# A change to a kernel

A Trainium2 kernel in raw Bass. Each change is traced through the code before it is run; then its result is given, and at the end why.

## The inputs

From the reference program:

~~~python
kernel_name = 'mk_audio_tower_d1_tok_audfeat1024_r4_31e672'
~~~

The reference program's inputs, by name, type and shape:

~~~text
x: float32 [32, 375, 80]
L0_tok_W1: float32 [640, 256]
L0_tok_b1: float32 [256]
L0_tok_W2: float32 [256, 256]
L0_tok_b2: float32 [256]
L0_tok_gamma: float32 [256]
L0_tok_beta: float32 [256]
L0_attn_kernel: float32 [3, 16, 256, 64]
L0_attn_WO: float32 [1, 1024, 256]
L0_ffn_shared_up: float32 [1, 256, 1024]
L0_ffn_shared_down: float32 [1, 1024, 256]
L0_ffn_routed_up: float32 [8, 256, 1024]
L0_ffn_routed_down: float32 [8, 1024, 256]
L0_ffn_router_w: float32 [256, 8]
~~~

## The kernel

This version passes the check below. Parts that the changes do not touch are left out, as marked.

~~~python
from contextlib import ExitStack
import concourse.bass as bass
from concourse import mybir
ALU = mybir.AluOpType
ACT = mybir.ActivationFunctionType
F32 = mybir.dt.float32
F32R = mybir.dt.float32r
I32 = mybir.dt.int32
U32 = mybir.dt.uint32
AX = mybir.AxisListType.X
P = 128
EPS = 1e-5
HI, LO = 0, 1
PASSES = ((HI, HI), (HI, LO), (LO, HI))
class Chain:
    def __init__(self, eng, sem, start=0):
        self.eng, self.sem, self.start, self.n = eng, sem, start, 0
    def then(self, ins):
        self.n += 1
        ins.then_inc(self.sem, 1)
        self.eng.wait_ge(self.sem, self.start + self.n)
def ge(eng, s, value):
    if not (isinstance(value, int) and value <= 0):
        eng.wait_ge(s, value)
ROOT_STEPS = 14
def seed(eng, y, v):
    return eng.tensor_scalar(y.bitcast(I32), v.bitcast(I32), 1, 0x7fffffff, ALU.logical_shift_right, ALU.bitwise_xor)
# ... lines 28 to 39 left out
def audio_tower_kernel(nc, x, W1, b1, W2, b2, gamma, beta, qkv_w, WO, sh_up, sh_down, rt_up, rt_down, router_w, out):
    B, L, D = x.shape
    STRIDE, FRAMES = 4, 8
    KF = STRIDE * D
    SL = 1 + (L + STRIDE - (L - FRAMES) % STRIDE - FRAMES) // STRIDE
    FG = SL + 1
    TP = SL
    HD = W2.shape[1]
    MC = HD // P
    GB = 4
    NG = B // GB
    N = GB * TP
    R = 124
    C = N // R
    NC = NG * C
    PITCH = C * P
    assert C * R == N and W2.shape[1] == 2 * P
    _, H, _, DH = qkv_w.shape
    NJ = H // 2
    SCALE = 1.0 / (DH * DH * H)
    F = sh_up.shape[2]
    FC = F // P
    E = rt_up.shape[0]
    ET = 256
    MAXT = -(-B * SL // ET)
    CAP = MAXT * ET
    ln_out = nc.dram_tensor("ln_out", (NG, P, 2, MC * N), F32).ap()
    slots = nc.dram_tensor("slots", (E * CAP, HD), F32).ap()
    with ExitStack() as ctx:
        def sb(c, name, shape, dt=F32):
            return c.enter_context(nc.sbuf_tensor(name, shape, dt))
        def ps(c, name, shape, dt=F32):
            return c.enter_context(nc.psum_tensor(name, shape, dt))
        def sem(c, name):
            return c.enter_context(nc.semaphore(name))
# ... lines 75 to 93 left out
        with ExitStack() as c:
            XW = 3 * P
            TK = FG
# ... lines 97 to 138 left out
            X_LOADS = 5
            TAPS = ((0, 0), (1, 0), (2, 0), (0, 1), (1, 1))
            W_PARTS = (range(0, 2), range(2, 3), range(3, 5), range(5, 7))
            ATTN_LOADS = {0: 1, 1: 1, 2: 1, 3: 1, 4: 1, 5: 1, 6: 2, 7: 2}
# ... lines 143 to 207 left out
                def turn(g, b):
                    if b == 0:
                        pe.wait_ge(x_in[g % 2], (g // 2 + 1) * X_LOADS * 16)
                    ge(pe, grp_lo, g * GB + (b - 1))
                    for q in range(3):
                        ins = pe.transpose(tr_ps[:, b % 2, q, 0:FG], frames[:, g % 2, b, q * P:(q + 1) * P],
                                           ident[0:FG, 0:FG])
                    ins.then_inc(turned, 1)
# ... lines 216 to 380 left out
        both = sb(ctx, "both", [R, C + 1, E], F32R)
        rank = sb(ctx, "rank", small)
        pick = sb(ctx, "pick", [R, 2, C, E])
# ... lines 384 to 391 left out
        pj_ps = ps(ctx, "pj_ps", [P, 2, 512])
# ... lines 393 to 395 left out
        filled = [sem(ctx, "filled_act"), sem(ctx, "filled_dve")]
        taken = [sem(ctx, "taken_act"), sem(ctx, "taken_dve")]
# ... lines 398 to 422 left out
        raw2_in = sem(ctx, "raw2_in")
        with ExitStack() as c:
            NU = 2 * NJ
            VW = 2 * P
            xg = sb(c, "xg", [P, 2, MC, N], F32R)
            qT = sb(c, "qT", [P, 2, N])
            kT = sb(c, "kT", [P, 2, N])
            v_rows = sb(c, "v_rows", [TP, 2, GB, VW])
# ... lines 431 to 439 left out
            o_ps = ps(c, "o_ps", [P, 512])
# ... lines 441 to 453 left out
            pv_done = sem(c, "pv_done")
# ... lines 455 to 457 left out
            block = c.enter_context(nc.Block())
            def tiles(kind):
                ahead, behind = kind != "last", kind != "first"
                t = ["q1", "k1", "v00", "v01", "v02", "v03"] + ["p10", "p11"] * ahead + ["q2", "k2", "v10", "v11", "q3", "k3"]
                t += ["v12", "v13", "q4", "k4", "v20", "v21", "q5", "k5", "v22", "v23"]
                t += ["z20", "z21"] * behind + ["q6", "k6", "v30", "v31"] + ["logits"] * behind + ["q7", "k7", "v32", "v33"]
                t += ["z10", "z11"] * ahead + ["rank"] * behind + ["q0", "k0"] * ahead
                return t
            def bank_of(tile):
                if tile[0] in "vz":
                    return int(tile[2]) % 2
                return 1 if tile[0] == "k" or tile in ("logits", "rank") else 0
            SERIES = {"start": ["p10", "p11", "z10", "z11", "q0", "k0"], "drain": ["z20", "z21", "logits", "rank"]}
            SERIES.update({kind: tiles(kind) for kind in ("first", "middle", "last")})
            def number(g, tile, back=0):
                bank = bank_of(tile)
                series = {kind: [t for t in ts if bank_of(t) == bank] for kind, ts in SERIES.items()}
                size = {kind: len(ts) for kind, ts in series.items()}
                before = size["start"] + size["first"]
                if not isinstance(g, int):
                    return (g - 1) * size["middle"] + (before + series["middle"].index(tile) + 1 - back * size["middle"])
                g -= back
                if g < 0:
                    return series["start"].index(tile) + 1
                if g == 0:
                    return size["start"] + series["first"].index(tile) + 1
                if g < NG - 1:
                    return before + (g - 1) * size["middle"] + series["middle"].index(tile) + 1
                before += (NG - 2) * size["middle"]
                if g == NG - 1:
                    return before + series["last"].index(tile) + 1
                return before + size["last"] + series["drain"].index(tile) + 1
            def begin(pe, g, tile):
                ge(pe, taken[bank_of(tile)], number(g, tile) - 1)
            HALVES = ((0, 2), (2, C))
            def rows_tile(pe, g, r, n):
                pe.wait_ge(affine, n + 1)
                begin(pe, g, "p1%d" % r)
                lo, hi = HALVES[r]
                for c in range(lo, hi):
                    for m in range(MC):
                        at = (c - lo) * HD + m * P
                        ins = pe.transpose(pj_ps[0:R, 0, at:at + P], hs[:, m, c * R:(c + 1) * R], ident[:, :])
                ins.then_inc(filled[0], 1)
            def back_tile(pe, g, i, m, n, x):
                pe.wait_ge(ln[i]["out"], n + 1)
                begin(pe, g, "z%d%d" % (i + 1, m))
                for c in range(C):
                    ins = pe.transpose(pj_ps[:, m, c * R:(c + 1) * R], x[:, c, m * P:(m + 1) * P], ident[0:R, 0:R])
                ins.then_inc(filled[m], 1)
            def logits_tile(pe, g, n):
                pe.wait_ge(taken[0], number(g, "z20"))
                begin(pe, g, "logits")
                for c in range(C):
                    for m in range(MC):
                        to = pj_ps[0:R, 1, c * 2 * E:(c + 1) * 2 * E]
                        pe.matmul(to, split2[:, HI, m, c * R:(c + 1) * R], rw_s[:, m, :, :].rearrange("p s e -> p (s e)"),
                                  start=(m == 0), stop=False)
                        ins = pe.matmul(to[:, 0:E], split2[:, LO, m, c * R:(c + 1) * R], rw_s[:, m, HI, :],
                                        start=False, stop=(m == 1))
                ins.then_inc(filled[1], 1)
            def rank_tile(pe, g, n):
                pe.wait_ge(masks_done, n + 1)
                begin(pe, g, "rank")
                to = pj_ps[0:R, 1, 0:(C + 1) * E]
                pe.matmul(to, before_w[:, :], both[:, :, :].rearrange("p c e -> p (c e)"), start=True, stop=False)
                for k in range(1, C + 1):
                    ins = pe.matmul(to[:, k * E:(C + 1) * E], ones_w[:, :],
                                    both[:, 0:C + 1 - k, :].rearrange("p c e -> p (c e)"), start=False, stop=(k == C))
                ins.then_inc(filled[1], 1)
            def take_rows(act, g, r, n):
                act.wait_ge(filled[0], number(g, "p1%d" % r))
                act.sem_inc(turned_there, 1)
                lo, hi = HALVES[r]
                act.activation(h_rows(n, lo * HD, hi * HD), pj_ps[0:R, 0, 0:(hi - lo) * HD], ACT.Copy).then_inc(taken[0], 1)
            def hi(act, g, i, m, n):
                act.wait_ge(filled[m], number(g, "z%d%d" % (i + 1, m)))
                if i == 0:
                    for b in range(2):
                        if m == 0 and not (isinstance(g, int) and g < 0):
                            act.wait_ge(filled[b], number(g, "v3%d" % (2 + b)))
                elif m == 0 and not (isinstance(n, int) and n == 0):
                    act.wait_ge(stored, n * 16)
                    act.wait_ge(filled[1], number(g, "logits", back=1))
                to = (xg, split2)[i]
                act.activation(to[:, HI, m, :], pj_ps[:, m, 0:N], ACT.Copy).then_inc(ln[i]["hi"], 1)
            def exp_logits(act, n):
                act.wait_ge(logits_shifted, n + 1)
                act.activation(ex[:, :, :], ex[:, :, :], ACT.Exp).then_inc(logits_exp, 1)
            LN_STEPS = 3 + ROOT_STEPS
            def moments(dve, g, i, n):
                ge(dve, ln[i]["chain"], n * LN_STEPS)
                for c in range(C):
                    if i == 1 and c == 0:
                        dve.wait_ge(h_added, n + 1)
                        dve.sem_inc(sums_there, 1)
                    if i == 0 and c in (0, 2):
                        dve.wait_ge(taken[0], number(g, "p1%d" % (c // 2)))
                        dve.sem_inc(rows_there, 1)
                    ins = dve.bn_stats(row_st[i][:, c, :], h_chunk(n, c))
                ins.then_inc(ln[i]["chain"], 1)
            def spread(dve, i, n):
                dve.wait_ge(ln[i]["chain"], n * LN_STEPS + 1)
                ge(dve, ln[i]["out"], n)
                dve.sem_inc(moments_there, 1)
                for c in range(C):
                    ins = dve.bn_aggr(row_mv[i][:, c, :], row_st[i][:, c, :])
                ins.then_inc(ln[i]["chain"], 1)
                dve.wait_ge(ln[i]["chain"], n * LN_STEPS + 2)
                dve.tensor_scalar(row_h[i][:, :], row_mv[i][:, :, 1], EPS, -0.5, ALU.add, ALU.mult)
                dve.tensor_scalar(row_t[i][:, :], row_mv[i][:, :, 1], EPS, None, ALU.add).then_inc(ln[i]["chain"], 1)
                dve.wait_ge(ln[i]["chain"], n * LN_STEPS + 3)
                seed(dve, row_r[i][:, :], row_t[i][:, :]).then_inc(ln[i]["chain"], 1)
            def root(eng, i, n, steps=range(1, ROOT_STEPS)):
                for step in steps:
                    eng.wait_ge(ln[i]["chain"], n * LN_STEPS + 3 + step)
                    newton(eng, step, row_r[i][:, :], row_h[i][:, :], row_t[i][:, :], root_consts(R)).then_inc(ln[i]["chain"], 1)
            def normalise(dve, g, i, n, to):
                dve.wait_ge(ln[i]["chain"], n * LN_STEPS + LN_STEPS)
                if to is x_rows and not (isinstance(n, int) and n == 0):
                    dve.wait_ge(scattered, n * (2 * C * 16))
                    dve.wait_ge(filled[1], number(g, "z21", back=1))
                    dve.sem_inc(rows_free, 1)
                for c in range(C):
                    ins = dve.tensor_scalar(to[:, c, :], h_chunk(n, c), row_mv[i][:, c, 0:1], row_r[i][:, c:c + 1],
                                            ALU.subtract, ALU.mult)
                ins.then_inc(ln[i]["out"], 1)
            def lo(dve, g, i, m, n):
                dve.wait_ge(ln[i]["hi"], n * MC + (m + 1))
                to, z = (xg, split2)[i], pj_ps[:, m, 0:N]
                dve.tensor_tensor(to[:, LO, m, :], z, to[:, HI, m, :], ALU.subtract).then_inc(taken[m], 1)
            def handed(dve, g):
                for m in range(MC):
                    dve.wait_ge(taken[m], number(g, "z2%d" % m))
                dve.sem_inc(split_done, 1)
            def keep(dve, n, x):
                dve.wait_ge(ln[1]["out"], n + 1)
                dve.tensor_tensor(h_rows(n), h_rows(n), x[:, :, :].rearrange("p c n -> p (c n)"), ALU.add).then_inc(kept, 1)
            R_STEPS = 11
            R_AFTER = {"max": 1, "shift": 2, "recip": 3, "scale": 4, "top": 5, "index": 6, "expert": 7, "masks": 8,
                       "both": 9, "pick": 10, "slots": 11}
            wide = lambda a: a.unsqueeze(2).broadcast_to(small)
            def route(dve, n, step, at=None):
                done = lambda ins: ins.then_inc(r_chain, 1)
                if step in R_AFTER:
                    dve.wait_ge(r_chain, n * R_STEPS + R_AFTER[step])
                if step == "copy":
                    done(dve.tensor_reduce(ex[:, :, :], at, AX, ALU.add))
                elif step == "max":
                    done(dve.tensor_reduce(row_mx[:, :], ex[:, :, :], AX, ALU.max))
                elif step == "shift":
                    dve.tensor_tensor(ex[:, :, :], ex[:, :, :], wide(row_mx[:, :]), ALU.subtract
                                      ).then_inc(logits_shifted, 1)
                elif step == "sum":
                    dve.wait_ge(logits_exp, n + 1)
                    done(dve.tensor_reduce(row_sum[:, :], ex[:, :, :], AX, ALU.add))
                elif step == "recip":
                    done(dve.reciprocal(row_sum[:, :], row_sum[:, :]))
                elif step == "scale":
                    done(dve.tensor_tensor(ex[:, :, :], ex[:, :, :], wide(row_sum[:, :]), ALU.mult))
                elif step == "top":
                    dve.sem_inc(probs_there, 1)
                    for c in range(C):
                        ins = dve.max(out=tops[:, c, :], in_=ex[:, c, :])
                    done(ins)
                elif step == "index":
                    dve.tensor_copy(p_q[:, :, bass.ds(n * C, C)].rearrange("p k c -> p c k"), tops[:, :, 0:2])
                    for c in range(C):
                        ins = dve.max_index(out=top_i[:, c, :], in_max=tops[:, c, :], in_values=ex[:, c, :])
                    done(ins)
                elif step == "expert":
                    done(dve.tensor_copy(idx[:, :, :], top_i[:, :, 0:2]))
                elif step == "masks":
                    every = numbers[:, :].unsqueeze(1).broadcast_to(small)
                    for k in range(2):
                        ins = dve.tensor_tensor(mask[:, k, :, :], idx[:, :, k:k + 1].broadcast_to(small), every, ALU.is_equal)
                    done(ins)
                elif step == "both":
                    dve.tensor_tensor(both[:, 0:C, :], mask[:, 0, :, :], mask[:, 1, :, :], ALU.add).then_inc(masks_done, 1)
                elif step == "rank":
                    ranks = at[:, 0:C * E].rearrange("p (c e) -> p c e", e=E)
                    done(dve.tensor_tensor(rank[:, :, :], ranks, next_row[:, :].unsqueeze(1).broadcast_to(small), ALU.add))
                elif step == "pick":
                    for k in range(2):
                        ins = dve.tensor_tensor(pick[:, k, :, :], mask[:, k, :, :], rank[:, :, :], ALU.mult)
                    done(ins)
                elif step == "slots":
                    dve.tensor_reduce(slot_f[:, :, :], pick[:, :, :, :], AX, ALU.add).then_inc(slots_known, 1)
                    ge(dve, scattered, n * (2 * C * 16))
                    dve.wait_ge(slots_known, n + 1)
                    dve.tensor_copy(slot_q[:, :, bass.ds(n * C, C)], slot_f[:, :, :])
                    dve.tensor_copy(slot_now[:, :, :], slot_f[:, :, :]).then_inc(slots_set, 1)
            def take_ranks(dve, g, n):
                dve.wait_ge(filled[1], number(g, "rank"))
                route(dve, n, "rank", pj_ps[0:R, 1, 0:(C + 1) * E])
                dve.wait_ge(r_chain, n * R_STEPS + 10)
                dve.tensor_tensor(next_row[:, :], next_row[:, :], pj_ps[0:R, 1, C * E:(C + 1) * E], ALU.add
                                  ).then_inc(taken[1], 1)
            def take_logits(dve, g, n):
                dve.wait_ge(filled[1], number(g, "logits"))
                route(dve, n, "copy", pj_ps[0:R, 1, 0:C * 2 * E].rearrange("p (c s e) -> p c e s", c=C, s=2))
                dve.wait_ge(r_chain, n * R_STEPS + 1)
                dve.sem_inc(taken[1], 1)
            def scatter(pool, n, i, x):
                if i == 0:
                    pool.wait_ge(slots_set, n + 1)
                    pool.wait_ge(ln[1]["out"], n + 1)
                    pool.wait_ge(cleared, E * 16)
                    pool.sem_inc(sending, 1)
                c, k = divmod(i, 2)
                pool.indirect_dma_start(
                    out=slots, out_offset=bass.IndirectOffsetOnAxis(ap=slot_now[:, k, c:c + 1], axis=0),
                    in_=x[:, c, :], in_offset=None).then_inc(scattered, 16)
# ... lines 671 to 702 left out
            def _(pe):
                def v_tile(g, tile):
                    jj, b = int(tile[1]), int(tile[2])
                    begin(pe, g, tile)
                    k = 0
                    for m in range(MC):
                        for dp, wp in PASSES:
                            at = m * 1024 + jj * VW
                            ins = pe.matmul(pj_ps[0:TP, b % 2, 0:VW], xg[:, dp, m, b * TP:(b + 1) * TP],
                                            wB[:, wp, at:at + VW], start=(k == 0), stop=(k == 5))
                            k += 1
                    ins.then_inc(filled[b % 2], 1)
                def qk_tile(g, tile):
                    t, j = (0, 1)[tile[0] == "k"], int(tile[1])
                    begin(pe, g, tile)
                    k = 0
                    for m in range(MC):
                        for wp, dp in PASSES:
                            at = m * 2048 + t * 1024 + j * P
                            ins = pe.matmul(pj_ps[:, t, 0:N], wA[:, wp, at:at + P], xg[:, dp, m, :],
                                            start=(k == 0), stop=(k == 5))
                            k += 1
                    ins.then_inc(filled[t], 1)
                def scores(g, j):
                    for t in range(2):
                        pe.wait_ge(taken[t], number(g, "qk"[t] + str(j), back=0 if j else 1))
                    ge(pe, shifted, g * NU + 2 * j)
                    for b in range(GB):
                        cols = slice(b * TP, (b + 1) * TP)
                        for h in range(2):
                            rows = slice(h * DH, (h + 1) * DH)
                            ins = pe.matmul(s_ps[:, h, cols], qT[rows, j % 2, cols], kT[rows, j % 2, cols],
                                            start=True, stop=True)
                    ins.then_inc(scores_done, 1)
                def turn(g, u):
                    ge(pe, turned_out, g * NU + u)
                    pe.wait_ge(scaled, g * NU + (u + 1))
                    for i in range(4):
                        ins = pe.transpose(t_ps[:, i * TP:(i + 1) * TP], prob[:, u % 4, i, :], ident[0:TP, 0:TP])
                    ins.then_inc(turned, 1)
                def values(g, j):
                    if j % 2 == 0:
                        for b in range(2, 4):
                            pe.wait_ge(taken[b % 2], number(g, "v%d%d" % (j // 2, b)))
                    pe.wait_ge(turned_out, g * NU + 2 * (j + 1))
                    ge(pe, o_lo, g * NJ + j)
                    for b in range(GB):
                        cols = slice(b * TP, (b + 1) * TP)
                        for h in range(2):
                            at = (j % 2) * P + h * DH
                            ins = pe.matmul(o_ps[h * DH:(h + 1) * DH, cols], v_rows[:, (j // 2) % 2, b, at:at + DH],
                                            probT[:, (2 * j + h) % 4, cols], start=True, stop=True)
                    ins.then_inc(pv_done, 1)
                def output(g, j, cs=range(C)):
                    pe.wait_ge(o_lo, g * NJ + (j + 1))
                    if j == 0:
                        ge(pe, h_added, g)
                    for c in cs:
                        for k, (wp, dp) in enumerate(PASSES):
                            at = 2048 + j * HD
                            ins = pe.matmul(y_ps[0:R, c // 2, c % 2 * HD:(c % 2 + 1) * HD],
                                            oT[:, j % 2, dp, c * R:(c + 1) * R], wB[:, wp, at:at + HD],
                                            start=(j == 0 and k == 0 and c != 1), stop=(j == NJ - 1 and k == 2 and c > 0))
                    if cs[-1] == C - 1:
                        ins.then_inc(wo_done, 1)
                def group(g, behind, ahead):
                    V = {0: "00 01", 1: "02 03", 3: "10 11", 5: "12 13", 7: "20 21", 9: "22 23", 11: "30 31", 12: "32 33"}
                    for s in range(NU):
                        if s > 0 and s % 2 == 0:
                            scores(g, s // 2)
                        if s % 2 == 0 and s // 2 + 1 < NJ:
                            qk_tile(g, "q%d" % (s // 2 + 1))
                            if s == 0:
                                scores(g, 0)
                            qk_tile(g, "k%d" % (s // 2 + 1))
                        for v in V.get(s, "").split():
                            v_tile(g, "v" + v)
                        if s >= 2:
                            turn(g, s - 2)
                        elif behind:
                            turn(g - 1, NU + s - 2)
                        if s == 1 and ahead:
                            rows_tile(pe, g, 0, g + 1)
                        if s == 9 and behind:
                            back_tile(pe, g, 1, 0, g - 1, x_rows)
                            back_tile(pe, g, 1, 1, g - 1, x_rows)
                        if s == 13 and ahead:
                            back_tile(pe, g, 0, 0, g + 1, z_rows)
                            back_tile(pe, g, 0, 1, g + 1, z_rows)
                        if s == NU - 1 and ahead:
                            pe.wait_ge(taken[1], number(g, "z11"))
                            qk_tile(g, "q0")
                        if s % 2 == 0 and s >= 4:
                            values(g, s // 2 - 2)
                        elif s % 2 == 0 and behind:
                            values(g - 1, NJ + s // 2 - 2)
                        if s in (13, 14):
                            output(g, 4, range(0, 2) if s == 13 else range(2, C))
                        elif s % 2 and s >= 5:
                            output(g, (s - 5) // 2)
                        elif s in (1, 3) and behind:
                            output(g - 1, NJ - 2 + s // 2)
                        if s == NU - 1 and behind:
                            rank_tile(pe, g, g - 1)
                        if s == NU - 1 and ahead:
                            qk_tile(g, "k0")
                        if s == 1 and ahead:
                            rows_tile(pe, g, 1, g + 1)
                        if s == 11 and behind:
                            logits_tile(pe, g, g - 1)
                def start():
                    rows_tile(pe, -1, 0, 0)
                    rows_tile(pe, -1, 1, 0)
                    back_tile(pe, -1, 0, 0, 0, z_rows)
                    back_tile(pe, -1, 0, 1, 0, z_rows)
                    pe.wait_ge(rw_lo, 1)
                    pe.wait_ge(ring_zero, 1)
                    pe.wait_ge(tri_set, 2)
                    pe.wait_ge(taken[1], number(-1, "z11"))
                    qk_tile(-1, "q0")
                    qk_tile(-1, "k0")
                def drain():
                    g = NG - 1
                    turn(g, NU - 2)
                    values(g, NJ - 2)
                    turn(g, NU - 1)
                    output(g, NJ - 2)
                    values(g, NJ - 1)
                    output(g, NJ - 1)
                run(pe, start, group, drain)
            @block.scalar
            def _(act):
                def take(g, tile):
                    act.wait_ge(filled[0], number(g, tile))
                def take_q(g, j, n):
                    take(g, "q%d" % j)
                    ge(act, scores_done, n * NJ + (j - 1))
                    act.activation(qT[:, j % 2, :], pj_ps[:, 0, 0:N], ACT.Copy).then_inc(taken[0], 1)
                def take_v(g, tile):
                    jj, b = int(tile[1]), int(tile[2])
                    take(g, tile)
                    ge(act, pv_done, g * NJ + 2 * (jj - 1))
                    act.activation(v_rows[:, jj % 2, b, :], pj_ps[0:TP, 0, 0:VW], ACT.Copy).then_inc(taken[0], 1)
                def normalise_batch(n):
                    if not (isinstance(n, int) and n == 0):
                        act.wait_ge(filled[0], number(n - 1, "p11", back=1))
                    for m in range(MC):
                        ins = act.activation(hs[:, m, :], hidden(n, m), ACT.Identity,
                                             bias=bn_shift[:, m:m + 1], scale=bn_scale[:, m:m + 1])
                    ins.then_inc(affine, 1)
# ... lines 853 to 859 left out
                def take_turned(g, u):
                    act.wait_ge(turned, g * NU + (u + 1))
                    ge(act, pv_done, g * NJ + (u // 2 - 1))
                    act.activation(probT[:, u % 4, :], t_ps[:, 0:4 * TP], ACT.Copy).then_inc(turned_out, 1)
                def take_o(g, j):
                    act.wait_ge(pv_done, g * NJ + (j + 1))
                    ge(act, wo_done, g * NJ + (j - 1))
                    act.activation(oT[:, j % 2, HI, :], o_ps[:, 0:N], ACT.Copy).then_inc(o_hi, 1)
                def group(g, behind, ahead):
                    V = {0: "00", 1: "02", 3: "10", 5: "12", 7: "20", 9: "22", 11: "30", 12: "32"}
                    for s in range(NU):
                        if s % 2 == 0 and s // 2 + 1 < NJ:
                            take_q(g, s // 2 + 1, g)
                        if s == NU - 1 and ahead:
                            take_q(g, 0, g + 1)
                        if s in V:
                            take_v(g, "v" + V[s])
                        if s >= 2:
                            take_turned(g, s - 2)
                        elif behind:
                            take_turned(g - 1, NU + s - 2)
                        if s == 1 and ahead:
                            take_rows(act, g, 0, g + 1)
                        if s == 9 and behind:
                            hi(act, g, 1, 0, g - 1)
                            hi(act, g, 1, 1, g - 1)
                        if s == 13 and ahead:
                            hi(act, g, 0, 0, g + 1)
                            hi(act, g, 0, 1, g + 1)
                        exps(g, s)
                        if s % 2 == 0 and s >= 4:
                            take_o(g, s // 2 - 2)
                        elif s % 2 == 0 and behind:
                            take_o(g - 1, NJ + s // 2 - 2)
                        if ahead:
                            if s == 0:
                                normalise_batch(g + 1)
                            if s == 1:
                                take_rows(act, g, 1, g + 1)
                        if behind:
                            if s == 12:
                                exp_logits(act, g - 1)
                        if not ahead and s >= 13:
                            shared_hi(s - 13)
                def shared_hi(q):
                    act.wait_ge(filled[1], number(NG - 1, "k7"))
                    act.wait_ge(raw2_in, 32)
                    cols = slice(q * 1024, (q + 1) * 1024)
                    act.activation(wA[:, HI, cols], raw2[:, cols], ACT.Copy).then_inc(sh_hi, 1)
                def start():
                    normalise_batch(0)
                    take_rows(act, -1, 0, 0)
                    take_rows(act, -1, 1, 0)
                    hi(act, -1, 0, 0, 0)
                    hi(act, -1, 0, 1, 0)
                    take_q(-1, 0, 0)
                def drain():
                    g = NG - 1
                    take_turned(g, NU - 2)
                    take_o(g, NJ - 2)
                    shared_hi(3)
                    take_turned(g, NU - 1)
                    take_o(g, NJ - 1)
                run(act, start, group, drain)
            @block.vector
            def _(dve):
                def take(g, tile):
                    dve.wait_ge(filled[1], number(g, tile))
                def take_k(g, j, n):
                    take(g, "k%d" % j)
                    ge(dve, scores_done, n * NJ + (j - 1))
                    dve.tensor_copy(kT[:, j % 2, :], pj_ps[:, 1, 0:N]).then_inc(taken[1], 1)
                def take_v(g, tile):
                    jj, b = int(tile[1]), int(tile[2])
                    take(g, tile)
                    ge(dve, pv_done, g * NJ + 2 * (jj - 1))
                    dve.tensor_copy(v_rows[:, jj % 2, b, :], pj_ps[0:TP, 1, 0:VW]).then_inc(taken[1], 1)
                def add(n):
                    dve.wait_ge(wo_done, n * NJ + NJ)
                    for i, (lo, hi) in enumerate(HALVES):
                        at = h_rows(n, lo * HD, hi * HD)
                        ins = dve.tensor_tensor(at, at, y_ps[0:R, i, 0:(hi - lo) * HD], ALU.add)
                    ins.then_inc(h_added, 1)
                def shift(g, u):
                    dve.wait_ge(scores_done, g * NJ + (u // 2 + 1))
                    s4 = s_ps[:, u % 2, 0:4 * TP].rearrange("p (i t) -> p i t", i=4)[:, :, 0:SL]
                    dve.tensor_reduce(mx[:, u % 2, :], s4, AX, ALU.max).then_inc(max_done, 1)
                    ge(dve, turned, g * NU + (u - 3))
                    dve.wait_ge(max_done, g * NU + (u + 1))
                    dve.tensor_tensor(prob[:, u % 4, :, 0:SL], s4, mx[:, u % 2, :].unsqueeze(2).broadcast_to([TP, 4, SL]),
                                      ALU.subtract).then_inc(shifted, 1)
# ... lines 951 to 954 left out
                def take_o(g, j):
                    dve.wait_ge(o_hi, g * NJ + (j + 1))
                    dve.tensor_tensor(oT[:, j % 2, LO, :], o_ps[:, 0:N], oT[:, j % 2, HI, :], ALU.subtract).then_inc(o_lo, 1)
                def routing(s, place, n):
                    plan = {12: ("max", "shift", ""), 13: ("sum", "recip", "scale top"), 14: ("", "", "index expert"),
                            15: ("", "masks both", "pick slots")}
                    for step in plan.get(s, ("", "", ""))[place].split():
                        route(dve, n, step)
                def group(g, behind, ahead):
                    V = {0: "01", 1: "03", 3: "11", 5: "13", 7: "21", 9: "23", 11: "31", 12: "33"}
                    for s in range(NU):
                        if s % 2 == 0:
                            shift(g, s)
                        if behind:
                            routing(s, 0, g - 1)
                        if s % 2 == 0 and s // 2 + 1 < NJ:
                            take_k(g, s // 2 + 1, g)
                        if s >= 1:
                            total(g, s - 1)
                        elif behind:
                            total(g - 1, NU - 1)
                        if s % 2 == 0:
                            shift(g, s + 1)
                        if behind:
                            routing(s, 1, g - 1)
                        if s == 13 and ahead:
                            lo(dve, g, 0, 0, g + 1)
                            lo(dve, g, 0, 1, g + 1)
                        if s in V:
                            take_v(g, "v" + V[s])
                        if s % 2 == 0 and s >= 4:
                            take_o(g, s // 2 - 2)
                        elif s % 2 == 0 and behind:
                            take_o(g - 1, NJ + s // 2 - 2)
                        if s == NU - 1 and behind:
                            take_ranks(dve, g, g - 1)
                        if s == NU - 1 and ahead:
                            take_k(g, 0, g + 1)
                        if s == 3 and behind:
                            add(g - 1)
                        if ahead:
                            if s == 2:
                                moments(dve, g, 0, g + 1)
                            if s == 3:
                                spread(dve, 0, g + 1)
                            if s == 11:
                                normalise(dve, g, 0, g + 1, z_rows)
                        if behind:
                            if s == 4:
                                moments(dve, g, 1, g - 1)
                                spread(dve, 1, g - 1)
                            if s == 7:
                                normalise(dve, g, 1, g - 1, x_rows)
                            if s == 9:
                                for m in range(MC):
                                    lo(dve, g, 1, m, g - 1)
                            if s == 10:
                                keep(dve, g - 1, x_rows)
                                handed(dve, g)
                            if s == 11:
                                take_logits(dve, g, g - 1)
                            routing(s, 2, g - 1)
                        if not ahead and s >= 14:
                            shared_lo(s - 14)
# ... lines 1019 to 1022 left out
                def start():
                    for e in range(E):
                        dve.memset(next_row[:, e:e + 1], float(e * CAP))
                        ins = dve.memset(numbers[:, e:e + 1], float(e))
                    ins = dve.memset(both[:, C, :].bitcast(F32), 0.0)
                    ins.then_inc(numbers_set, 1)
                    dve.wait_ge(numbers_set, 1)
                    moments(dve, -1, 0, 0)
                    spread(dve, 0, 0)
                    root(dve, 0, 0)
                    normalise(dve, -1, 0, 0, z_rows)
                    lo(dve, -1, 0, 0, 0)
                    lo(dve, -1, 0, 1, 0)
                    take_k(-1, 0, 0)
                def drain():
                    g = NG - 1
                    total(g, NU - 1)
                    take_o(g, NJ - 2)
                    shared_lo(2)
                    shared_lo(3)
                    take_o(g, NJ - 1)
                    add(g)
                run(dve, start, group, drain)
            @block.gpsimd
            def _(pool):
                THIRDS = (range(1, 6), range(6, 10), range(10, ROOT_STEPS))
                def group(g, behind, ahead, scattering=True):
                    for u in range(NU):
                        pool.wait_ge(recip_done, g * NU + (u + 1))
                        p = prob[:, u % 4, :, 0:SL]
                        pool.tensor_tensor(p, p, rc[:, u % 2, :].unsqueeze(2).broadcast_to([TP, 4, SL]), ALU.mult
                                           ).then_inc(scaled, 1)
                        if u in (4, 5, 6) and behind:
                            root(pool, 1, g - 1, THIRDS[u - 4])
                        if u in (7, 8, 9) and ahead:
                            root(pool, 0, g + 1, THIRDS[u - 7])
                        if scattering:
                            for i in ((0, 1), (2,), (3,), (4,), (5,))[u] if u < 5 else ():
                                scatter(pool, g - 2, i, x_rows)
                def start():
                    pool.memset(zeros[:, :].bitcast(F32), 0.0).then_inc(ring_zero, 1)
                    tri = before_w[:, :].bitcast(F32)
                    pool.memset(tri, 1.0).then_inc(ones_set, 1)
                    pool.memset(ones_w[:, :].bitcast(F32), 1.0).then_inc(tri_set, 1)
                    pool.wait_ge(ones_set, 1)
                    pool.affine_select(out=before_w[:, :], in_=tri, compare_op=ALU.is_gt, fill=0.0, base=0,
                                       pattern=[[1, R]], channel_multiplier=-1).then_inc(tri_set, 1)
                    pool.wait_ge(rw_in, 16)
                    pool.tensor_tensor(rw_s[:, :, HI, :], rw[:, :, :], zero_c[:, 0:1].unsqueeze(2).broadcast_to([P, MC, E]),
                                       ALU.add).then_inc(rw_hi, 1)
                    pool.wait_ge(rw_hi, 1)
                    pool.tensor_tensor(rw_s[:, :, LO, :], rw[:, :, :], rw_s[:, :, HI, :], ALU.subtract).then_inc(rw_lo, 1)
# ... lines 1075 to 1081 left out
        with ExitStack() as c:
            G1 = 3
            YR = 8
# ... lines 1085 to 1127 left out
            LN, LG = NG - 1, NG
# ... lines 1129 to 1189 left out
            def _(sp):
                SPLIT = ((0, 112), (112, R))
# ... lines 1192 to 1386 left out
                def split(g, f):
                    dve.wait_ge(gelu_done, g * FC + (f + 1))
                    dve.tensor_tensor(act_s[:, LO, f, :], up_ps[:, f % 4, 0:N], act_s[:, HI, f, :], ALU.subtract
                                      ).then_inc(act_lo, 1)
                def add(g, c):
                    dve.wait_ge(dn_done, g * C + (c + 1))
                    if g == LN:
                        dve.wait_ge(combined, NC)
                    dve.tensor_tensor(h_chunk(g, c), h_chunk(g, c), dn_chunk(c), ALU.add).then_inc(summed, 1)
# ... lines 1396 to 1491 left out
_INS = ["x", "L0_tok_W1", "L0_tok_b1", "L0_tok_W2", "L0_tok_b2", "L0_tok_gamma", "L0_tok_beta", "L0_attn_kernel",
        "L0_attn_WO", "L0_ffn_shared_up", "L0_ffn_shared_down", "L0_ffn_routed_up", "L0_ffn_routed_down",
        "L0_ffn_router_w"]
def kernel(**inputs):
# ... lines 1496 to 1500 left out
    for name in _INS:
        a = np.ascontiguousarray(inputs[name])
        arrays[f"in_{name}"] = a
        args.append(nc.dram_tensor(f"in_{name}", a.shape, mybir.dt.from_np(a.dtype), kind="ExternalInput").ap())
    shape = (inputs["x"].shape[0], 93, inputs["L0_tok_W2"].shape[1])
    args.append(nc.dram_tensor("out_0", shape, F32, kind="ExternalOutput").ap())
# ... lines 1507 to 1510 left out
~~~

## The check

Each version is built for the chip and then run in the instruction-level simulator with its race detector on. The run must end, and the outputs must be finite and agree with the reference within bounds. A version can fail by a data race, a semaphore race, a deadlock, NaN or inf, wrong values, a read of memory that it has not written, or a refusal by the build. The simulator fills memory that was never written with NaN and refuses most reads of bytes that still belong to an earlier tile.

## Change 1, to the kernel above

~~~diff
--- before.py
+++ after.py
@@ -423,7 +423,7 @@
         raw2_in = sem(ctx, "raw2_in")
         with ExitStack() as c:
             NU = 2 * NJ
-            VW = 2 * P
+            VW = 4 * P
             xg = sb(c, "xg", [P, 2, MC, N], F32R)
             qT = sb(c, "qT", [P, 2, N])
             kT = sb(c, "kT", [P, 2, N])
@@ -458,11 +458,10 @@
             block = c.enter_context(nc.Block())
             def tiles(kind):
                 ahead, behind = kind != "last", kind != "first"
-                t = ["q1", "k1", "v00", "v01", "v02", "v03"] + ["p10", "p11"] * ahead + ["q2", "k2", "v10", "v11", "q3", "k3"]
-                t += ["v12", "v13", "q4", "k4", "v20", "v21", "q5", "k5", "v22", "v23"]
-                t += ["z20", "z21"] * behind + ["q6", "k6", "v30", "v31"] + ["logits"] * behind + ["q7", "k7", "v32", "v33"]
-                t += ["z10", "z11"] * ahead + ["rank"] * behind + ["q0", "k0"] * ahead
-                return t
+                t = ["q1", "k1", "v00", "v01"] + ["p10"] * ahead + ["q2", "k2", "v02"] + ["p11"] * ahead + ["v03", "q3", "k3"]
+                t += ["v10", "q4", "k4", "v11", "q5", "k5", "v12"] + ["z20", "z21"] * behind + ["q6", "k6"]
+                t += ["logits"] * behind + ["v13", "q7", "k7"] + ["z10", "z11"] * ahead + ["rank"] * behind
+                return t + ["q0", "k0"] * ahead
             def bank_of(tile):
                 if tile[0] in "vz":
                     return int(tile[2]) % 2
@@ -535,7 +534,7 @@
                 if i == 0:
                     for b in range(2):
                         if m == 0 and not (isinstance(g, int) and g < 0):
-                            act.wait_ge(filled[b], number(g, "v3%d" % (2 + b)))
+                            act.wait_ge(filled[b], number(g, "v1%d" % (2 + b)))
                 elif m == 0 and not (isinstance(n, int) and n == 0):
                     act.wait_ge(stored, n * 16)
                     act.wait_ge(filled[1], number(g, "logits", back=1))
@@ -741,16 +740,16 @@
                         ins = pe.transpose(t_ps[:, i * TP:(i + 1) * TP], prob[:, u % 4, i, :], ident[0:TP, 0:TP])
                     ins.then_inc(turned, 1)
                 def values(g, j):
-                    if j % 2 == 0:
+                    if j % 4 == 0:
                         for b in range(2, 4):
-                            pe.wait_ge(taken[b % 2], number(g, "v%d%d" % (j // 2, b)))
+                            pe.wait_ge(taken[b % 2], number(g, "v%d%d" % (j // 4, b)))
                     pe.wait_ge(turned_out, g * NU + 2 * (j + 1))
                     ge(pe, o_lo, g * NJ + j)
                     for b in range(GB):
                         cols = slice(b * TP, (b + 1) * TP)
                         for h in range(2):
-                            at = (j % 2) * P + h * DH
-                            ins = pe.matmul(o_ps[h * DH:(h + 1) * DH, cols], v_rows[:, (j // 2) % 2, b, at:at + DH],
+                            at = (j % 4) * P + h * DH
+                            ins = pe.matmul(o_ps[h * DH:(h + 1) * DH, cols], v_rows[:, j // 4, b, at:at + DH],
                                             probT[:, (2 * j + h) % 4, cols], start=True, stop=True)
                     ins.then_inc(pv_done, 1)
                 def output(g, j, cs=range(C)):
@@ -766,7 +765,7 @@
                     if cs[-1] == C - 1:
                         ins.then_inc(wo_done, 1)
                 def group(g, behind, ahead):
-                    V = {0: "00 01", 1: "02 03", 3: "10 11", 5: "12 13", 7: "20 21", 9: "22 23", 11: "30 31", 12: "32 33"}
+                    V = {0: "v00", 1: "v01", 2: "v02", 3: "v03", 5: "v10", 7: "v11", 9: "v12", 11: "v13"}
                     for s in range(NU):
                         if s > 0 and s % 2 == 0:
                             scores(g, s // 2)
@@ -775,41 +774,35 @@
                             if s == 0:
                                 scores(g, 0)
                             qk_tile(g, "k%d" % (s // 2 + 1))
-                        for v in V.get(s, "").split():
-                            v_tile(g, "v" + v)
+                        if s % 2 == 0 and s >= 6:
+                            output(g, s // 2 - 3)
+                        elif s % 2 == 0 and behind:
+                            output(g - 1, NJ + s // 2 - 3)
+                        if s == 10 and behind:
+                            logits_tile(pe, g, g - 1)
+                        if s in V:
+                            v_tile(g, V[s])
+                        if s == NU - 1 and behind:
+                            rank_tile(pe, g, g - 1)
+                        if s == NU - 1 and ahead:
+                            qk_tile(g, "q0")
+                            qk_tile(g, "k0")
                         if s >= 2:
                             turn(g, s - 2)
                         elif behind:
                             turn(g - 1, NU + s - 2)
-                        if s == 1 and ahead:
-                            rows_tile(pe, g, 0, g + 1)
+                        if s in (1, 2) and ahead:
+                            rows_tile(pe, g, s - 1, g + 1)
                         if s == 9 and behind:
                             back_tile(pe, g, 1, 0, g - 1, x_rows)
                             back_tile(pe, g, 1, 1, g - 1, x_rows)
                         if s == 13 and ahead:
                             back_tile(pe, g, 0, 0, g + 1, z_rows)
                             back_tile(pe, g, 0, 1, g + 1, z_rows)
-                        if s == NU - 1 and ahead:
-                            pe.wait_ge(taken[1], number(g, "z11"))
-                            qk_tile(g, "q0")
                         if s % 2 == 0 and s >= 4:
                             values(g, s // 2 - 2)
                         elif s % 2 == 0 and behind:
                             values(g - 1, NJ + s // 2 - 2)
-                        if s in (13, 14):
-                            output(g, 4, range(0, 2) if s == 13 else range(2, C))
-                        elif s % 2 and s >= 5:
-                            output(g, (s - 5) // 2)
-                        elif s in (1, 3) and behind:
-                            output(g - 1, NJ - 2 + s // 2)
-                        if s == NU - 1 and behind:
-                            rank_tile(pe, g, g - 1)
-                        if s == NU - 1 and ahead:
-                            qk_tile(g, "k0")
-                        if s == 1 and ahead:
-                            rows_tile(pe, g, 1, g + 1)
-                        if s == 11 and behind:
-                            logits_tile(pe, g, g - 1)
                 def start():
                     rows_tile(pe, -1, 0, 0)
                     rows_tile(pe, -1, 1, 0)
@@ -823,6 +816,7 @@
                     qk_tile(-1, "k0")
                 def drain():
                     g = NG - 1
+                    output(g, NJ - 3)
                     turn(g, NU - 2)
                     values(g, NJ - 2)
                     turn(g, NU - 1)
@@ -841,8 +835,8 @@
                 def take_v(g, tile):
                     jj, b = int(tile[1]), int(tile[2])
                     take(g, tile)
-                    ge(act, pv_done, g * NJ + 2 * (jj - 1))
-                    act.activation(v_rows[:, jj % 2, b, :], pj_ps[0:TP, 0, 0:VW], ACT.Copy).then_inc(taken[0], 1)
+                    ge(act, pv_done, g * NJ + 4 * (jj - 1))
+                    act.activation(v_rows[:, jj, b, :], pj_ps[0:TP, 0, 0:VW], ACT.Copy).then_inc(taken[0], 1)
                 def normalise_batch(n):
                     if not (isinstance(n, int) and n == 0):
                         act.wait_ge(filled[0], number(n - 1, "p11", back=1))
@@ -866,7 +860,7 @@
                     ge(act, wo_done, g * NJ + (j - 1))
                     act.activation(oT[:, j % 2, HI, :], o_ps[:, 0:N], ACT.Copy).then_inc(o_hi, 1)
                 def group(g, behind, ahead):
-                    V = {0: "00", 1: "02", 3: "10", 5: "12", 7: "20", 9: "22", 11: "30", 12: "32"}
+                    V = {0: "00", 2: "02", 5: "10", 9: "12"}
                     for s in range(NU):
                         if s % 2 == 0 and s // 2 + 1 < NJ:
                             take_q(g, s // 2 + 1, g)
@@ -878,8 +872,8 @@
                             take_turned(g, s - 2)
                         elif behind:
                             take_turned(g - 1, NU + s - 2)
-                        if s == 1 and ahead:
-                            take_rows(act, g, 0, g + 1)
+                        if s in (1, 2) and ahead:
+                            take_rows(act, g, s - 1, g + 1)
                         if s == 9 and behind:
                             hi(act, g, 1, 0, g - 1)
                             hi(act, g, 1, 1, g - 1)
@@ -894,10 +888,8 @@
                         if ahead:
                             if s == 0:
                                 normalise_batch(g + 1)
-                            if s == 1:
-                                take_rows(act, g, 1, g + 1)
                         if behind:
-                            if s == 12:
+                            if s == 11:
                                 exp_logits(act, g - 1)
                         if not ahead and s >= 13:
                             shared_hi(s - 13)
@@ -932,8 +924,8 @@
                 def take_v(g, tile):
                     jj, b = int(tile[1]), int(tile[2])
                     take(g, tile)
-                    ge(dve, pv_done, g * NJ + 2 * (jj - 1))
-                    dve.tensor_copy(v_rows[:, jj % 2, b, :], pj_ps[0:TP, 1, 0:VW]).then_inc(taken[1], 1)
+                    ge(dve, pv_done, g * NJ + 4 * (jj - 1))
+                    dve.tensor_copy(v_rows[:, jj, b, :], pj_ps[0:TP, 1, 0:VW]).then_inc(taken[1], 1)
                 def add(n):
                     dve.wait_ge(wo_done, n * NJ + NJ)
                     for i, (lo, hi) in enumerate(HALVES):
@@ -956,15 +948,17 @@
                     dve.wait_ge(o_hi, g * NJ + (j + 1))
                     dve.tensor_tensor(oT[:, j % 2, LO, :], o_ps[:, 0:N], oT[:, j % 2, HI, :], ALU.subtract).then_inc(o_lo, 1)
                 def routing(s, place, n):
-                    plan = {12: ("max", "shift", ""), 13: ("sum", "recip", "scale top"), 14: ("", "", "index expert"),
-                            15: ("", "masks both", "pick slots")}
+                    plan = {11: ("max", "shift", ""), 12: ("sum", "recip", "scale top"), 13: ("", "", "index expert"),
+                            14: ("", "masks both", ""), 15: ("", "", "pick slots")}
                     for step in plan.get(s, ("", "", ""))[place].split():
                         route(dve, n, step)
                 def group(g, behind, ahead):
-                    V = {0: "01", 1: "03", 3: "11", 5: "13", 7: "21", 9: "23", 11: "31", 12: "33"}
+                    V = {1: "01", 3: "03", 7: "11", 11: "13"}
                     for s in range(NU):
                         if s % 2 == 0:
                             shift(g, s)
+                        if s == NU - 1 and behind:
+                            take_ranks(dve, g, g - 1)
                         if behind:
                             routing(s, 0, g - 1)
                         if s % 2 == 0 and s // 2 + 1 < NJ:
@@ -986,24 +980,21 @@
                             take_o(g, s // 2 - 2)
                         elif s % 2 == 0 and behind:
                             take_o(g - 1, NJ + s // 2 - 2)
-                        if s == NU - 1 and behind:
-                            take_ranks(dve, g, g - 1)
                         if s == NU - 1 and ahead:
                             take_k(g, 0, g + 1)
-                        if s == 3 and behind:
+                        if s == 4 and behind:
                             add(g - 1)
                         if ahead:
-                            if s == 2:
+                            if s == 3:
                                 moments(dve, g, 0, g + 1)
-                            if s == 3:
                                 spread(dve, 0, g + 1)
-                            if s == 11:
+                            if s == 12:
                                 normalise(dve, g, 0, g + 1, z_rows)
                         if behind:
-                            if s == 4:
+                            if s == 5:
                                 moments(dve, g, 1, g - 1)
                                 spread(dve, 1, g - 1)
-                            if s == 7:
+                            if s == 8:
                                 normalise(dve, g, 1, g - 1, x_rows)
                             if s == 9:
                                 for m in range(MC):
@@ -1011,7 +1002,7 @@
                             if s == 10:
                                 keep(dve, g - 1, x_rows)
                                 handed(dve, g)
-                            if s == 11:
+                            if s == 10:
                                 take_logits(dve, g, g - 1)
                             routing(s, 2, g - 1)
                         if not ahead and s >= 14:
@@ -1052,10 +1043,10 @@
                         p = prob[:, u % 4, :, 0:SL]
                         pool.tensor_tensor(p, p, rc[:, u % 2, :].unsqueeze(2).broadcast_to([TP, 4, SL]), ALU.mult
                                            ).then_inc(scaled, 1)
-                        if u in (4, 5, 6) and behind:
-                            root(pool, 1, g - 1, THIRDS[u - 4])
-                        if u in (7, 8, 9) and ahead:
-                            root(pool, 0, g + 1, THIRDS[u - 7])
+                        if u in (5, 6, 7) and behind:
+                            root(pool, 1, g - 1, THIRDS[u - 5])
+                        if u in (8, 9, 10) and ahead:
+                            root(pool, 0, g + 1, THIRDS[u - 8])
                         if scattering:
                             for i in ((0, 1), (2,), (3,), (4,), (5,))[u] if u < 5 else ():
                                 scatter(pool, g - 2, i, x_rows)
~~~

### Trace

1. The hunks, in order.
 - `VW` goes from 256 to 512. This touches `v_rows`, `pj_ps[0:TP, b % 2, 0:VW]` and the `wB` columns.
 - `tiles` gets a new order with eight v tiles instead of sixteen, so every threshold from `number` on `filled` and `taken` moves.
 - `hi` with i == 0 waits on v12/v13 instead of v32/v33.
 - `values` uses j % 4 and j // 4 on `v_rows`.
 - PE `group`: new V; `output` moves to even s; logits moves to s=10; rank, q0 and k0 come before `turn`; p11 moves to s=2. The line `pe.wait_ge(taken[1], number(g, "z11"))` is removed.
 - PE `drain` gains `output(g, NJ - 3)`.
 - ACT: `take_v` bound, V, `take_rows`, `exp_logits` at s=11.
 - DVE: `take_v`, routing plan, V, `take_ranks` earlier, and add/moments/spread/normalise shifted by about one step.
 - Pool: the `root` thirds move one unit later.

2. Shapes. `shape` has 93 rows, so TP=SL=93, N=372, C=3 and R=124. HD=256 gives MC=2. The offset `m * 1024 + jj * VW` and the s=0..12 plan fit NJ=8, NU=16, DH=64. With VW=512 one v tile fills 512 fp32, exactly one 2 KiB bank, the largest matmul output per the Trainium skill's PSUM page. The last `wB` column is 1024+512+511=2047, just below WO at 2048. `v_rows` grows from 8 to 16 KiB per partition. The total cannot be formed from the printed lines.

3. Do the three engines follow the list?
 - List, bank 0 (middle group): q1 v00 p10 q2 v02 p11 q3 v10 q4 q5 v12 z20 q6 q7 z10 q0.
 - List, bank 1: k1 v01 k2 v03 k3 k4 v11 k5 z21 k6 logits v13 k7 z11 rank k0.
 - PE by s: 0: q1 k1 v00; 1: v01 p10; 2: q2 k2 v02 p11; 3: v03; 4: q3 k3; 5: v10; 6: q4 k4; 7: v11; 8: q5 k5; 9: v12 z20 z21; 10: q6 k6 logits; 11: v13; 12: q7 k7; 13: z10 z11; 15: rank q0 k0. Both bank orders match.
 - ACT takes q1 v00 / p10 / q2 v02 p11 / q3 / v10 / q4 / q5 / v12, then z20, q6, q7, z10, q0. DVE takes k1, v01, k2, v03, k3, k4, v11, k5, z21, k6, logits, v13, k7, z11, rank, k0. They agree.

4. Are `v_rows` slots overwritten early? Slot jj=0 of group g waits pv_done ≥ 8g-4, which is `values(g-1,3)`, the last reader of slot 0. Slot jj=1 waits 8g, which is `values(g-1,7)`, issued at s=2 before v10 at s=5. `values(g,4)` at s=12 waits v12 and v13, the last tile of each bank, so v10 and v11 are covered. The bounds on `pv_done` settle this.

5. Outputs. `output(j)` for j=0..4 runs at s=6..14. Then 5, 6, 7 run at s=0, 2, 4 of the next group, or in `drain` as 5, 6, 7. `take_o(j)` at s=2j+4 waits for output j-2, issued at s=2j+2. `output(0)` at s=6 needs h_added g, produced by `add` on DVE at s=4, which needs output 7 at PE s=4. No cycle appears.

6. LayerNorm and routing. `moments(0)` at s=3 waits p10 and p11, taken at s=1 and 2. Root 1 runs at pool u=5..7; u=7 needs `total(7)`, which DVE issues at s=8 before `normalise(1)`. Root 0 ends at u=10, needing `total(10)` at s=11; normalise is at s=12. `exp_logits` at ACT s=11 needs the shift at DVE s=11; the sum follows at s=12. `r_chain` runs copy 1, max 2, sum 3, recip 4, scale 5, top 6, index 7, expert 8, masks 9, rank 10, pick 11, with `take_ranks` ahead of pick at s=15. Masks come at DVE s=14, before the PE rank at s=15. These waits resolve.

7. `hi` with i=0 overwrites `xg`, whose last reader is now k7, after v13. Does the weaker wait expose k7? ACT also waits filled[0] ≥ z10, incremented by a transpose issued after k7. The skill's TensorE page states that MATMULs start and complete in program order, so k7 has finished reading.

8. The removed wait. `qk_tile(g, "q0")` reads `xg[:, dp, m, :]` for m = 0 and 1, both HI and LO. Writers are ACT `hi(…, 0, m)` and DVE `lo(dve, g, 0, m, g + 1)`, the latter with `.then_inc(taken[m], 1)`. `begin(q0)` waits only on taken[0], that is z10, the m=0 half. Who orders the m=1 half? In a middle group, `rank_tile` stands just before q0, and its `begin` waits taken[1] ≥ number(rank)-1, which is z11. That replaces the removed line.

9. Group 0 has no rank: `if s == NU - 1 and behind: rank_tile`, and `tiles("first")` sets behind false while ahead is true. `run` is left out, but the "first" series leaves rank out in just this way. Does another PE wait between z11 (s=13) and q0 (s=15) cover `lo(0,1)`?
 - `scores(7)`: taken q7 and k7, and shifted ≥ 14, whose last increment is `shift(13)` at DVE s=12.
 - `output(4)`: o_lo ≥ 5, `take_o(4)` at DVE s=12.
 - `turn(12)`: scaled ≥ 13, from pool after `total(12)`, which DVE issues at s=13 before the two `lo` calls; turned_out ≥ 12 is `take_turned(11)`, before `hi` on ACT.
 - `values(5)`: turned_out ≥ 12 and o_lo ≥ 5; 5 % 4 is not 0, so there is no v wait.
 - q0 `begin`: taken[0] ≥ z10, incremented by `lo(0,0)`.
 
 None follows `lo(0,1)`. `turn(13)`, which would need `total(13)` at DVE s=14, now comes after q0 and k0. `begin(k0)` does wait for z11, but only after q0 has been issued.

10. Hence in group 0 the q0 matmuls for m=1 read `xg[:, LO, 1, :]` while DVE `lo(0,1)` may still be writing it. The HI half, from ACT `hi(0,1)`, is equally unordered, since PE learns of it only through that same `lo`. The `start()` code keeps `pe.wait_ge(taken[1], number(-1, "z11"))` for the same read.

11. Weighing. Tile order, slots, routing and outputs close. The unordered pair in step 10 lies on every run of group 0, whatever the timing, since no semaphore chain connects writer and reader. Wrong values could follow from it, but the detector should meet the pair first. A space refusal from the 8 KiB growth is possible but cannot be shown. The forecast is a data race on `xg` between `lo` of z11 and the q0 matmul.

Verdict before the run: it fails with a data race (chance of passing: 6 in 100).

### Result

The version failed with a data race.

~~~text
RaceCondition: Single-core race (core 0)
READ(xg) without proper synchronization with prior op WRITE(xg) which is Activation instruction #176, but this READ is only synchronized with Activation instructions through #175.
Prior Instruction I-3666 : ACT Activation wait:S[filled_dve]>=14 out=[dt.float32r@xg_set+372:[[1488, 128], [1, 372]]] in=[dt.float32@pj_ps_set+512:[[1024, 128], [1, 372]], 0, 1, 0] func=ActivationFunctionType.Copy  update:S[ln1_hi]++1
Current Instruction I-1637 :  PE Matmult out=[dt.float32@pj_ps_set:[[1024, 128], [1, 372]]] in=[dt.float32r@xg_set+372:[[1488, 128], [1, 372]], dt.float32r@wA_set+2048:[[8192, 128], [1, 128]]] start_tensor_calc=False stop_tensor_calc=False tile_size=(128, 128) tile_position=(0, 0) 
~~~

## Trying a fix

Steps 9 and 10 found this. The READ is q0 on PE: `xg` offset 372 is HI, m = 1. The prior WRITE is ACT `hi` of z11, waiting on filled_dve 14, z11's number in group 0. The deleted `taken[1]` wait must return before q0.

~~~diff
--- before.py
+++ after.py
@@ -786,4 +786,5 @@
                             rank_tile(pe, g, g - 1)
                         if s == NU - 1 and ahead:
+                            pe.wait_ge(taken[1], number(g, "z11"))
                             qk_tile(g, "q0")
                             qk_tile(g, "k0")
~~~

DVE `lo` of z11 waits for ACT's HI copy before it raises `taken[1]`, so the wait orders both halves before q0. DVE reaches that `lo` at s=13 without needing q0, so no cycle forms. In middle groups `rank_tile` already waited for the same count. The remaining risk is a second fault in left-out lines; the build and the first groups already got past the space question, so a pass is likely. Chance of passing: 85 in 100.

The patched version passed the check.

The pass confirms the restored wait and the absence of a second fault in the simulator; the patched version was not run on a chip. The patch cures the fault and gives up only q0's unsafe start before `lo` of z11. Issuing k0 before q0 looks like another cure, since `begin` for k0 awaits z11; it was not run. "the first groups already got past the space question" overstates: the message stops at group 0's q0, and only the build bears on space.

## Why change 1 failed

Engines are ordered only through semaphores, by the skill's architecture page, so a reader on another engine, with no barrier between, must await an increment that follows each write it reads. Before the change, an explicit `taken[1]` wait before q0 supplied that for the m=1 half; `begin` for q0 covers only the other bank. A chip could read stale or partly written `xg`, so it could be harmed too (not run).

The trace in hindsight. The forecast was right. Steps 8 to 10 decided it. Step 11 is false in naming the pair met first, "between `lo` of z11 and the q0 matmul": the message names the ACT `hi` write, which step 10 had listed as equally unordered. Step 1 overstates in "every threshold from `number` on `filled` and `taken` moves": the start series and the first two tiles of each bank in group 0 keep their numbers. The other counts recount correctly. Step 9 rested on `run`, left out, for group 0 using the "first" series; the threshold in the message confirms it. The patched version settles the space doubt and, for the simulator, the tile order, slots and routing of steps 3 to 7.

To carry over. When a reorder drops an explicit wait because another instruction's wait now stands in front, check the groups where that instruction is absent, such as the first, and check every half of the buffer the reader touches.
